# A change to a kernel

A Trainium2 kernel in raw Bass. Each change is traced through the code before it is run; then its result is given, and at the end why.

## The inputs

The reference program's inputs, by name, type and shape:

~~~text
x: float32 [16, 128, 512]
ctx_2048: float32 [16, 128, 512]
mask_BxS2_ik0: int32 [16, 128]
mask_Bx1xSxS2_ff0: float32 [16, 1, 128, 128]
L0_xattn_Wg: float32 [64, 128]
L0_xattn_bg: float32 [64]
L0_xattn_Wtheta: float32 [64, 128]
L0_xattn_btheta: float32 [64]
L0_xattn_Wphi: float32 [64, 128]
L0_xattn_bphi: float32 [64]
L0_xattn_Wz: float32 [128, 64]
L0_xattn_bz: float32 [128]
L0_xattn_gamma: float32 [128]
L0_xattn_beta: float32 [128]
L1_xattn_q_w: float32 [512, 512]
L1_xattn_q_b: float32 [512]
L1_xattn_kv_w: float32 [512, 1024]
L1_xattn_kv_b: float32 [1024]
L1_xattn_out_w: float32 [512, 512]
L1_xattn_out_b: float32 [512]
L1_xattn_postnorm_w: float32 [512]
L1_xattn_mlp_w1: float32 [512, 2048]
L1_xattn_mlp_b1: float32 [2048]
L1_xattn_mlp_w2: float32 [2048, 512]
L1_xattn_mlp_b2: float32 [512]
L2_xattn_ln1_w: float32 [512]
L2_xattn_ln1_b: float32 [512]
L2_xattn_ln2_w: float32 [512]
L2_xattn_ln2_b: float32 [512]
L2_xattn_maa_x: float32 [512]
L2_xattn_maa_w1: float32 [512, 160]
L2_xattn_maa_w2: float32 [5, 32, 512]
L2_xattn_maa_stack: float32 [1, 5, 512]
L2_xattn_time_decay: float32 [512]
L2_xattn_td_w1: float32 [512, 64]
L2_xattn_td_w2: float32 [64, 512]
L2_xattn_u: float32 [32, 16, 1]
L2_xattn_Wr: float32 [512, 512]
L2_xattn_Wk: float32 [512, 512]
L2_xattn_Wv: float32 [512, 512]
L2_xattn_Wg: float32 [512, 512]
L2_xattn_Wo: float32 [512, 512]
L2_xattn_gn_w: float32 [512]
L2_xattn_gn_b: float32 [512]
L2_xattn_ffn_maa_k: float32 [512]
L2_xattn_ffn_maa_r: float32 [512]
L2_xattn_Wfk: float32 [512, 512]
L2_xattn_Wfr: float32 [512, 512]
L2_xattn_Wfv: float32 [512, 512]
L3_xattn_Wq: float32 [512, 512]
L3_xattn_bq: float32 [512]
L3_xattn_Wk: float32 [512, 128]
L3_xattn_bk: float32 [128]
L3_xattn_Wv: float32 [512, 128]
L3_xattn_bv: float32 [128]
L3_xattn_Wo: float32 [512, 512]
L3_xattn_bo: float32 [512]
L3_xattn_gamma: float32 [512]
L3_xattn_beta: float32 [512]
~~~

## The kernel

This version passes the check below. Parts that the changes do not touch are left out, as marked.

~~~python
from contextlib import ExitStack
import concourse.bass as bass
from concourse import mybir
F32 = mybir.dt.float32
I32 = mybir.dt.int32
ALU = mybir.AluOpType
ACT = mybir.ActivationFunctionType
AX = mybir.AxisListType
B = 16
P = 128
D = 512
NC = D // P
# ... lines 13 to 31 left out
        self.ready, self.free, self.banks, self.per_batch = ready, free, banks, per_batch
# ... lines 33 to 37 left out
    def read(self, i, k):
        return i * self.per_batch + k + len(self.banks)
# ... lines 40 to 47 left out
class Steps:
# ... lines 49 to 52 left out
    def tick(self):
        self.n += 1
        assert self.n <= self.per_batch, "more steps than per_batch"
# ... lines 56 to 61 left out
def layer0(nc, a, PS, sem, C, cols, rows, rows1, ident, hsum, halfs, s_const, s_ident, bn_scale, bn_shift, l0_out,
           weights1, s_w1):
    with ExitStack() as ctx:
        def sb(name, shape, dt=F32):
            return ctx.enter_context(nc.sbuf_tensor(name, shape, dt))
# ... lines 67 to 92 left out
        rings = dict(tp=([4, 5], 2), g=([6], 1), f=([0, 1], 4), t=([2, 3], 4), o=([7], 2))
# ... lines 94 to 96 left out
        with nc.Block() as block:
            @block.sync
            def _(sp):
# ... lines 100 to 103 left out
                sp.dma_start(rows[:, :, :], a["rows"].unsqueeze(0).to_broadcast([P, len(ROWS) - ROWS1, D])).then_inc(s_const, 16)
                sp.dma_start(rows1[:, :, :], a["rows1"].unsqueeze(0).to_broadcast([P, ROWS1, D])).then_inc(s_const, 16)
# ... lines 106 to 110 left out
            def _(pool):
                nc.gpsimd.memset(ident[:, :], 0.0).then_inc(s_ident, 1)
                nc.gpsimd.memset(halfs[:, :], -0.5).then_inc(s_ident, 1)
# ... lines 114 to 119 left out
                nc.gpsimd.tensor_tensor(bnt[:, 1:2], bnt[:, 0:1], halfs[:, 0:1], ALU.pow).then_inc(s_bnv, 1)
# ... lines 121 to 194 left out
            def _(act):
                TP, G, F, O = (ring(k) for k in ("tp", "g", "f", "o"))
                act.wait_ge(s_const, 64)
                def theta_phi(i):
                    TP.begin(i)
                    for dst, bias in ((theta, "btheta"), (phi, "bphi")):
                        b = TP.next()
                        act.wait_ge(TP.ready, TP.count)
                        nc.scalar.activation(dst[:, :], PS[b][0:CI, :], ACT.Identity, bias=C(bias, 0, CI))\
# ... lines 204 to 210 left out
                def exps(i):
                    F.begin(i)
                    for c in range(NC):
                        b = F.next()
                        act.wait_ge(s_nmax, NC * i + c + 1)
                        nc.scalar.activation(probs[:, c, :], PS[b][:, :], ACT.Exp, bias=nmax[:, c:c + 1],
                                             accum_out=rsum[:, c:c + 1]).then_inc(F.free, 1)
                def copy_y(i):
# ... lines 219 to 221 left out
                    nc.scalar.activation(y[:, :], PS[b][0:CI, :], ACT.Identity, bias=C("bg", 0, CI)).then_inc(O.free, 1)
                def copy_z(i):
# ... lines 224 to 228 left out
                    nc.scalar.activation(wy[:, :], PS[b][:, :], ACT.Identity, bias=C("bz")).then_inc(O.free, 1)
# ... lines 230 to 249 left out
            def _(dve):
# ... lines 251 to 258 left out
                def normalise(i):
                    for c in range(NC):
                        dve.wait_ge(F.free, F.read(i, c + 1))
                        nc.vector.reciprocal(rinv[:, c:c + 1], rsum[:, c:c + 1]).then_inc(s_rinv, 1)
                        dve.wait_ge(s_rinv, NC * i + c + 1)
                        nc.vector.tensor_scalar(probs[:, c, :], probs[:, c, :], rinv[:, c:c + 1], None, ALU.mult)\
# ... lines 265 to 287 left out
                nc.vector.tensor_scalar(bnt[:, 0:1], mv[:, 1:2], 1e-5, None, ALU.add).then_inc(s_bnv, 1)
                dve.wait_ge(s_bnv, 3)
                nc.vector.tensor_scalar(bn_scale[:, :], bnt[:, 1:2], C("bn_gamma"), None, ALU.mult).then_inc(s_bnv, 1)
                dve.wait_ge(s_bnv, 4)
                nc.vector.tensor_scalar(bn_shift[:, :], mv[:, 0:1], bn_scale[:, :], -1.0, ALU.mult, ALU.mult)\
                    .then_inc(s_bnv, 1)
                dve.wait_ge(s_bnv, 5)
                nc.vector.tensor_scalar(bn_shift[:, :], bn_shift[:, :], C("bn_beta"), None, ALU.add).then_inc(s_bnv, 1)
                dve.wait_ge(s_bnv, 6)
def layer1(nc, a, PS, sem, C, R, cols_of, ident, halfs, bn_scale, bn_shift, l0_out, l1_out, weights):
# ... lines 298 to 307 left out
    with ExitStack() as ctx:
        def sb(name, shape, dt=F32):
            return ctx.enter_context(nc.sbuf_tensor(name, shape, dt))
# ... lines 311 to 328 left out
        sq = sb("squares", [P, D])
        ss = sb("sumsq", [P, 1])
        ms = sb("mean_square", [P, 1])
        rstd = sb("rstd1", [P, 1])
# ... lines 333 to 353 left out
        rings = dict(d=([0, 1], 2 * NG), a=([2, 3], 6), o=([4], 4), h=([5, 6], NF // 4), m=([7], 2))
# ... lines 355 to 357 left out
        with nc.Block() as block:
            @block.sync
            def _(sp):
                A, DR = ring("a"), ring("d")
                def load(i):
                    sp.dma_start(wyin[:, :], l0_out[i]).then_inc(s_in, 16)
                    sp.dma_start(xin[:, :], a["x"][i]).then_inc(s_in, 16)
                    sp.dma_start(maski[:, :], a["mask1"][i].unsqueeze(0).to_broadcast([P, P])).then_inc(s_mask, 16)
# ... lines 366 to 373 left out
            def _(pool):
# ... lines 375 to 377 left out
                def batch(i, first=False):
                    pool.wait_ge(s_bn, i + 1)
                    nc.gpsimd.tensor_tensor(lat[:, :], lat[:, :], xin[:, :], ALU.add).then_inc(s_lat, 1)
# ... lines 381 to 383 left out
                    nc.gpsimd.tensor_tensor(latb[:, :], lat[:, :], R("out_b"), ALU.add).then_inc(s_latb, 1)
                    if not first:
                        pool.wait_ge(M.free, M.read(i - 1, 2))
                    nc.gpsimd.tensor_tensor(latb2[:, :], lat[:, :], R("b2"), ALU.add).then_inc(s_latb2, 1)
                    pool.wait_ge(s_ms, i + 1)
                    nc.gpsimd.tensor_tensor(rstd[:, :], ms[:, :], halfs[:, 0:1], ALU.pow).then_inc(s_rstd, 1)
# ... lines 390 to 553 left out
            def _(act):
                DR, A, O, H, M = (ring(k) for k in "daohm")
                act.wait_ge(s_ones, 2)
                def batch_norm(i, first=False):
# ... lines 558 to 561 left out
                    nc.scalar.activation(lat[:, :], wyin[:, :], ACT.Identity, bias=bn_shift[:, :], scale=bn_scale[:, :])\
# ... lines 563 to 569 left out
                def copy_q(i):
                    b = A.next()
                    act.wait_ge(A.ready, A.count)
                    for c in range(NC):
                        ac = nc.scalar.activation(qT[:, c, :], PS[b][:, c * P:(c + 1) * P], ACT.Identity, bias=C("q_b", c))
                    ac.then_inc(A.free, 1)
                def copy_k(i):
                    for half in range(2):
                        b = A.next()
                        act.wait_ge(A.ready, A.count)
                        for e in range(2):
                            c = 2 * half + e
                            ac = nc.scalar.activation(kT[:, c, :], PS[b][:, e * 256:(e + 1) * 256], ACT.Identity,
                                                      bias=C("k_b", c))
# ... lines 584 to 590 left out
                def gelu(i, j):
# ... lines 592 to 595 left out
                    for f in range(4):
                        ac = nc.scalar.activation(gT[:, 4 * j + f, :], PS[b][:, f * P:(f + 1) * P], ACT.Gelu_apprx_tanh,
                                                  bias=C("b1", 4 * j + f))
                    ac.then_inc(H.free, 1)
                def exps(i, g):
                    act.wait_ge(DR.free, DR.read(i, score_job(g)))
                    for h in pair(g):
                        ac = nc.scalar.activation(probs[:, h, :], probs[:, h, :], ACT.Exp, bias=nmax[:, h:h + 1],
                                                  scale=-1.0)
                    ac.then_inc(s_exp, 1)
                def squares(i):
                    act.wait_ge(O.free, O.read(i, 4))
                    nc.scalar.activation(sq[:, :], ao[:, :], ACT.Square, accum_out=ss[:, :]).then_inc(s_ss, 1)
# ... lines 609 to 637 left out
            def _(dve):
                DR, O, M = (ring(k) for k in "dom")
                dve.wait_ge(s_ones, 2)
                def mask(i):
                    dve.wait_ge(s_mask, 16 * i + 16)
                    nc.vector.tensor_scalar(negm[:, 0:P], maski[:, :], 0.0, -NEG, ALU.is_equal, ALU.mult)\
                        .then_inc(s_negm, 1)
                    dve.wait_ge(s_negm, i + 1)
                def maxima(i, g):
# ... lines 647 to 649 left out
                    for e, h in enumerate(pair(g)):
                        mx = nc.vector.tensor_tensor_reduce(probs[:, h, :], PS[b][:, e * 256:(e + 1) * 256], negm[:, :],
                                                            -1.0 / D1, 3.0e38, ALU.add, ALU.min, nmax[:, h:h + 1])
# ... lines 653 to 658 left out
                def normalise(i, half):
# ... lines 660 to 663 left out
                    nc.vector.reciprocal(r, ps[:, :, D1]).then_inc(s_rinv, 1)
                    dve.wait_ge(s_rinv, 2 * i + half + 1)
                    nc.vector.tensor_tensor(attn[:, 256 * half:256 * half + 256].rearrange("p (h d) -> p h d", h=8),
                                            ps[:, :, 0:D1], r.unsqueeze(2).to_broadcast([P, 8, D1]), ALU.mult)\
                        .then_inc(O.free, 1)
                def copy_attnT(i):
                    b = O.next()
                    dve.wait_ge(O.ready, O.count)
                    nc.vector.tensor_tensor(attnT[:, :, :], PS[b][:, :].rearrange("p (c t) -> p c t", c=NC),
                                            cols_of("v_b").unsqueeze(2).to_broadcast([P, NC, P]), ALU.add)\
                        .then_inc(O.free, 1)
                def residual(i):
# ... lines 676 to 678 left out
                    nc.vector.tensor_tensor(ao[:, :], PS[b][:, :], latb[:, :], ALU.add).then_inc(O.free, 1)
                def rms_norm(i):
                    dve.wait_ge(s_ss, i + 1)
                    nc.vector.tensor_scalar(ms[:, :], ss[:, :], 1.0 / D, 1e-6, ALU.mult, ALU.add).then_inc(s_ms, 1)
                    dve.wait_ge(s_rstd, i + 1)
                    nc.vector.tensor_scalar(an[:, :], ao[:, :], rstd[:, :], None, ALU.mult).then_inc(s_an, 1)
                def copy_normed(i):
# ... lines 686 to 688 left out
                    nc.vector.tensor_tensor(nT[:, :, :], PS[b][:, :].rearrange("p (c t) -> p c t", c=NC),
                                            cols_of("post_w").unsqueeze(2).to_broadcast([P, NC, P]), ALU.mult)\
                        .then_inc(M.free, 1)
                def output(i):
# ... lines 693 to 696 left out
                    nc.vector.tensor_tensor(xo[:, :], PS[b][:, :], latb2[:, :], ALU.add).then_inc(M.free, 1)
# ... lines 698 to 723 left out
def layers23(nc, a, PS, sem, C, R, CS, ident, hsum, halfs, l1_out):
# ... lines 725 to 727 left out
    with ExitStack() as ctx:
        def sb(name, shape, dt=F32):
            return ctx.enter_context(nc.sbuf_tensor(name, shape, dt))
        def flat(t):
            return t[:, :, :].rearrange("p c t -> p (c t)")
# ... lines 733 to 739 left out
        Wv3 = sb("Wv3", [P, NC, KV3 * D3])
        spread = sb("spread", [P, JS, P])
        gather = sb("gather", [P, JS, P])
        blocks = sb("head_blocks", [P, 2, P])
        x = sb("x_in2", [P, D])
        row1 = sb("state_row1", [P, NC])
        st6 = sb("ln1_stats", [P, 6])
        mv = sb("ln1_mean_var", [P, 2])
        ve = sb("ln1_var_eps", [P, 1])
        rstd = sb("ln1_rstd", [P, 1])
        nx = sb("ln1_x", [P, D])
        xaT = sb("xaT", [P, NC, P + 1])
        sx = sb("shifted", [P, NC, P])
        z = sb("z", [P, NC, P])
        t5 = sb("t5", [P, NM - 1, P])
        t5b = sb("t5b", [P, P])
        xm = [sb(f"xm{f}", [P, NC, P]) for f in range(NM)]
        u1 = sb("u1", [P, P])
        kT = sb("kT2", [P, NC, P])
        rT = sb("rT2", [P, NC, P])
        vT = sb("vT2", [P, NC, P])
# ... lines 761 to 766 stand in the diff
        bonus = sb("bonus", [P, NC, P])
        kv = [sb(f"kv{q}", [P, NC, P]) for q in range(3)]
        state = [sb(f"states{q}", [P, NC, P]) for q in range(2)]
        rs = [sb(f"r_states{q}", [P, NC, P]) for q in range(2)]
        xcT = sb("xcT", [P, NC, P + 1])
        x1 = sb("x1", [P, D])
        st6b = sb("ln2_stats", [P, 6])
        mvb = sb("ln2_mean_var", [P, 2])
# ... lines 775 to 781 stand in the diff
        ctxT = sb("ctxT3", [P, NC, P])
        mask = sb("mask3", [P, P])
        x3T = sb("x3T", [P, NC, P])
        x3b = sb("x3_bo", [P, D])
        qT = sb("qT3", [P, G3, P])
        kS = sb("kT3", [P, P])
        kbd = sb("k_blocks", [P, KV3, P])
        v3 = sb("v3", [P, KV3 // 2, 2, V2])
        sc = [sb(f"scores{q}", [P, G3, P]) for q in range(3)]
        scT = [sb(f"probsT3_{q}", [P, G3, P]) for q in range(2)]
        nmax = sb("nmax3", [P, KV3, G3])
        rsum = sb("rsum3", [P, KV3, G3])
        rinv = sb("rinv3", [P, KV3, G3])
        rrep = sb("rinv3_repeated", [P, G3, KV3, D3])
        attn = sb("attn3", [P, G3, P])
        attnT = x3T
        y = rrep[:, :, :, :].rearrange("p a b d -> p (a b d)")
        lst6 = sb("ln3_stats", [P, 6])
        lmv = sb("ln3_mean_var", [P, 2])
        lve = sb("ln3_var_eps", [P, 1])
        lrstd = sb("ln3_rstd", [P, 1])
        out = sb("out3", [P, D])
        s_w2 = sem("l2_weights_loaded")
        s_w3 = sem("l3_weights_loaded")
        s_zero = sem("l23_zeros_made")
# ... lines 807 to 812 left out
        s_rstd1 = sem("p_ln1_rstd_ready")
# ... lines 814 to 824 left out
        s_grstd = sem("w_gn_rstd_ready")
        s_scaled = sem("w_gn_scaled")
# ... lines 827 to 829 left out
        s_rstd2 = sem("w_ln2_rstd_ready")
# ... lines 831 to 846 left out
        s_rstd3 = sem("a_ln_rstd_ready")
# ... lines 848 to 850 left out
        rings = dict(pd=([3], NM), pa=([4], 8), w=([0, 1], JS + 8), ad=([5], KV3 + 1), aa=([6], 4 + KV3))
        S = {k: (sem(f"{k}_psum_ready"), sem(f"{k}_psum_free")) for k in rings}
        J_XA, J_T5, J_U1, J_K, J_Z, J_R, J_V, J_G = range(1, 9)
        J_BONUS, J_MEAN = 1, JS + 2
        J_GVAR, J_WO, J_XC, J_FK, J_FR, J_FV = (J_MEAN + k for k in range(1, 7))
# ... lines 856 to 859 left out
        beside = {0: [("a_q",)], 1: [("p_xa",)], 2: [("a_kv",)], 3: [("p_shift",)], 4: [("p_t5",)],
                  5: [("a_score", 0)], 6: [("p_mix", 0), ("a_exp", 0)], 7: [("a_score", 1)],
                  8: [("p_mix", 1), ("a_turn", 0), ("a_exp", 1)], 9: [("a_score", 2)],
                  10: [("p_mix", 2), ("a_value", 0), ("a_turn", 1), ("a_exp", 2)], 11: [("a_score", 3)],
                  12: [("p_mix", 3), ("a_value", 1), ("a_turn", 2), ("a_exp", 3)], 13: [("a_score", 4)],
                  14: [("p_mix", 4), ("a_value", 2), ("a_turn", 3), ("a_exp", 4)]}
        ORDER = [("a_x",), ("p_ln1",), ("w_bonus",)]
        for j in range(JS + LAG):
            ORDER += [("w_step", j)] + beside.get(j, [])
        ORDER += [("p_u1",), ("a_score", 5), ("w_og",), ("a_exp", 5), ("p_k",), ("w_mean",), ("p_w",), ("a_value", 3),
                  ("a_turn", 4), ("w_var",), ("a_score", 6), ("p_r",), ("p_ruk",), ("w_scale",), ("w_gnorm",), ("a_exp", 6),
                  ("w_gate",), ("w_out",), ("a_value", 4), ("a_turn", 5), ("a_score", 7), ("p_v",), ("w_ln2",),
                  ("a_exp", 7), ("w_xc",), ("a_value", 5), ("a_turn", 6), ("p_g",), ("a_rinv",), ("w_fk",),
                  ("a_value", 6), ("a_turn", 7), ("w_fr",), ("p_gate",), ("a_value", 7), ("a_norm",), ("w_fv",),
                  ("a_out",), ("a_ln",), ("a_store",)]
        def steps(eng, segments, begin):
            def step(p, w, av):
                index = dict(p=p, w=w, a=av)
                for stage in "pwa":
                    if index[stage] is not None:
                        begin(stage, index[stage])
                for name, *k in ORDER:
                    if index[name[0]] is not None and name in segments:
                        segments[name](index[name[0]], *k)
            step(0, None, None)
            step(1, 0, None)
            with eng.Fori(2, B) as i:
                step(i, i - 1, i - 2)
            step(None, B - 1, B - 2)
            step(None, None, B - 1)
        with nc.Block() as block:
            @block.sync
            def _(sp):
# ... lines 893 to 895 left out
                def load_w(i):
                    sp.dma_start(s0[:, :, :], a["state"][i]).then_inc(s_inW, 16)
# ... lines 898 to 915 left out
                sp.dma_start(maa_w1[:, :, :], a["maa_w1"]).then_inc(s_w2, 16)
                sp.dma_start(maa_w2[:, :], a["maa_w2"][0:P]).then_inc(s_w2, 16)
                sp.dma_start(maa_w2b[:, :], a["maa_w2"][P:2 * P]).then_inc(s_w2, 16)
                sp.dma_start(td_w1[:, :, :], a["td_w1"]).then_inc(s_w2, 16)
                sp.dma_start(td_w2[:, :], a["td_w2"]).then_inc(s_w2, 16)
                for n in ("Wk", "Wr", "Wv", "Wg"):
                    sp.dma_start(W[n][:, :, :], a[n]).then_inc(s_w2, 16)
                load_w(0)
                reload_p(1)
                for t, n in ((spread, "spread"), (gather, "gather"), (blocks, "blocks"), (W["Wo"], "Wo"),
                             (W["Wfk"], "Wfk"), (W["Wfr"], "Wfr"), (W["Wfv"], "Wfv"), (W["Wq3"], "Wq3"),
                             (Wk3, "Wk3"), (Wv3, "Wv3"), (W["Wo3"], "Wo3")):
                    sp.dma_start(t[:, :, :], a[n]).then_inc(s_w3, 16)
                load_a(0)
                reload_w(1)
                with sp.Fori(2, B) as i:
                    reload_p(i)
                    reload_a(i - 1)
                    reload_w(i)
                reload_a(B - 1)
            @block.gpsimd
            def _(pool):
# ... lines 938 to 946 stand in the diff
                        pool.wait_ge(s_z, i)
# ... lines 948 to 954 stand in the diff
                        .then_inc(s_xm, 1)
                def w_step(i, j):
                    if not 1 <= j <= JS:
                        return
                    j -= 1
                    pool.wait_ge(s_scan, JS * i + j + 1)
                    if j >= 2:
                        pool.wait_ge(s_sum, JS * i + j - 1)
                    nc.gpsimd.tensor_tensor(rs[j % 2][:, :, :], state[j % 2][:, :, :], rT[:, :, :], ALU.mult)\
                        .then_inc(s_prod, 1)
                def w_var(i):
                    pool.wait_ge(WR.free, WR.read(i, J_GVAR))
                    power(flat(gvar), flat(gvar), D).then_inc(s_grstd, 1)
                def w_out(i):
                    pool.wait_ge(s_inW, 48 * i + 48)
# ... lines 970 to 976 stand in the diff
                def a_kv(i):
                    pool.wait_ge(AA.free, AA.read(i, J3_KV))
                    nc.gpsimd.tensor_tensor(kbd[:, :, :], kS[:, :].unsqueeze(1).to_broadcast([P, KV3, P]),
                                            hsum[:, :].unsqueeze(2).to_broadcast([P, KV3, P]), ALU.mult)\
                        .then_inc(s_kbd, 1)
                def a_norm(i):
                    pool.wait_ge(s_rinv, i + 1)
                    pool.sem_inc(s_hold, 1)
                    nc.gpsimd.tensor_copy(rrep[:, :, :, :], rinv[:, :, :].rearrange("p g c -> p c g").unsqueeze(3)
# ... lines 986 to 993 stand in the diff
                for k in rings:
                    pe.sem_inc(S[k][1], len(rings[k][0]))
                pe.sem_inc(s_og, 1)
                pe.sem_inc(s_attn, 1)
                PD, PA, WR, AD, AA = (ring(k) for k in ("pd", "pa", "w", "ad", "aa"))
                def begin(stage, i):
                    for r in dict(p=(PD, PA), w=(WR,), a=(AD, AA))[stage]:
                        r.begin(i)
                    if stage == "w" and isinstance(i, int) and i == 0:
                        pe.wait_ge(s_w3, 16 * 11)
                def turn4(r, src):
                    b = r.next()
                    pe.wait_ge(r.free, r.count)
                    for c in range(NC):
                        mm = nc.tensor.transpose(PS[b][:, c * P:(c + 1) * P], src[:, c * P:(c + 1) * P], ident[:, :])
                    mm.then_inc(r.ready, 1)
                def channel_major(r, w, xT):
                    b = r.next()
                    pe.wait_ge(r.free, r.count)
                    for m in range(NC):
                        for c in range(NC):
                            mm = nc.tensor.matmul(PS[b][:, m * P:(m + 1) * P], w[:, c, m * P:(m + 1) * P], xT[:, c, :],
# ... lines 1016 to 1023 left out
                def over_head(r, k, src):
                    b = r.next()
                    pe.wait_ge(r.free, r.count)
                    nc.tensor.matmul(PS[b][:, :], blocks[:, k, :], flat(src), start=True, stop=True).then_inc(r.ready, 1)
# ... lines 1028 to 1040 left out
                def p_mix(i, f):
# ... lines 1042 to 1068 left out
                def w_bonus(i):
                    pe.wait_ge(s_ruk, i + 1)
                    over_head(WR, 0, ruk)
                def w_step(i, j):
                    if j < JS:
                        b = WR.next()
                        pe.wait_ge(WR.free, WR.count)
                        nc.tensor.matmul(PS[b][:, :], spread[:, j, :], flat(vT), start=True, stop=True).then_inc(WR.ready, 1)
                    if j >= LAG:
# ... lines 1078 to 1081 left out
                        nc.tensor.matmul(PS[OSUM][:, :], gather[:, j, :], flat(rs[j % 2]), start=(j == 0), stop=(j == JS - 1))\
                            .then_inc(s_sum, 1)
                def w_mean(i):
                    pe.wait_ge(s_og, i + 2)
                    over_head(WR, 1, og)
                def w_var(i):
                    pe.wait_ge(s_sq, i + 1)
                    over_head(WR, 1, sq)
                def w_out(i):
                    pe.wait_ge(s_gated, i + 1)
                    token_major(WR, W["Wo"], gated)
                def w_xc(i):
                    pe.wait_ge(s_nx2, i + 1)
                    turn4(WR, nx2)
                def w_fk(i):
                    pe.wait_ge(s_xk2, i + 1)
                    channel_major(WR, W["Wfk"], xk2)
                def w_fr(i):
# ... lines 1100 to 1104 left out
                def a_x(i):
                    pe.wait_ge(s_x3, i + 1)
                    turn4(AA, x3)
                def a_q(i):
# ... lines 1109 to 1126 left out
                    mm.then_inc(AD.ready, 1)
                def a_turn(i, u):
                    pe.wait_ge(s_exp, KV3 * i + u + 1)
                    turn4(AA, flat(sc[u % 3]))
                def a_value(i, u):
                    if u == 0:
                        pe.wait_ge(s_attn, i + 1)
                    pe.wait_ge(AA.free, AA.read(i, J3_KV + 1 + u))
                    nc.tensor.matmul(PS[OAV][V2 * (u // 2):V2 * (u // 2 + 1), :], v3[:, u // 2, u % 2, :], flat(scT[u % 2]),
                                     start=(u % 2 == 0), stop=(u % 2 == 1)).then_inc(s_av, 1)
                def a_norm(i):
                    pe.wait_ge(s_rrep, i + 1)
                    turn4(AA, y)
                def a_out(i):
                    pe.wait_ge(s_attnT, i + 1)
                    token_major(AD, W["Wo3"], attnT)
                pe.wait_ge(s_w2, 16 * 9)
                steps(pe, dict(p_xa=p_xa, p_t5=p_t5, p_mix=p_mix, p_u1=p_u1, p_w=p_w, p_k=projected(0, "Wk"),
                               p_r=projected(3, "Wr"), p_v=projected(2, "Wv"), p_g=projected(4, "Wg"),
                               w_bonus=w_bonus, w_step=w_step, w_mean=w_mean, w_var=w_var, w_out=w_out, w_xc=w_xc,
                               w_fk=w_fk, w_fr=w_fr, w_fv=w_fv, a_x=a_x, a_q=a_q, a_kv=a_kv, a_score=a_score,
                               a_turn=a_turn, a_value=a_value, a_norm=a_norm, a_out=a_out), begin)
# ... lines 1149 to 1155 stand in the diff
                    return ps[:, :].rearrange("p (c t) -> p c t", c=NC)
                def next_bank(r):
                    b = r.next()
                    act.wait_ge(r.ready, r.count)
                    return PS[b]
                def later(i):
                    return not isinstance(i, int) or i > 0
                def scaled(dst, ps, w, b, free):
                    for c in range(NC):
                        ac = nc.scalar.activation(dst[:, c, 1:P + 1], ps[:, c * P:(c + 1) * P], ACT.Identity,
                                                  bias=C(b, c), scale=C(w, c))
                    ac.then_inc(free, 1)
                def p_xa(i):
                    ps = next_bank(PA)
                    if later(i):
                        act.wait_ge(s_xm, NM * i)
                    scaled(xaT, ps, "ln1_w", "ln1_b", PA.free)
                def p_t5(i):
                    ps = next_bank(PA)
                    if later(i):
                        act.wait_ge(PD.ready, PD.written(i - 1, NM))
                    for f in range(NM - 1):
# ... lines 1178 to 1180 left out
                def p_u1(i):
                    ps = next_bank(PA)
                    nc.scalar.activation(u1[0:DD, :], ps[0:DD, 0:P], ACT.Tanh).then_inc(PA.free, 1)
                def p_w(i):
                    ps = next_bank(PA)
                    for c in range(NC):
                        ac = nc.scalar.activation(z[:, c, :], ps[:, c * P:(c + 1) * P], ACT.Exp, bias=C("decay", c))
# ... lines 1188 to 1190 left out
                        act.wait_ge(s_scan, JS * i)
                    nc.scalar.activation(wS[:, :, 1:P], z[:, :, 0:P - 1], ACT.Exp, scale=-1.0).then_inc(s_wS, 1)
                def p_k(i):
                    ps = next_bank(PA)
                    if later(i):
                        act.wait_ge(s_scan, JS * i)
                    nc.scalar.activation(kT[:, :, :], c4(ps), ACT.Copy).then_inc(PA.free, 1)
                def p_r(i):
                    ps = next_bank(PA)
                    if later(i):
                        act.wait_ge(s_prod, JS * i)
                    nc.scalar.activation(rT[:, :, :], c4(ps), ACT.Copy).then_inc(PA.free, 1)
                def p_v(i):
                    ps = next_bank(PA)
                    nc.scalar.activation(vT[:, :, :], c4(ps), ACT.Copy).then_inc(PA.free, 1)
                def p_g(i):
                    ps = next_bank(PA)
                    nc.scalar.activation(z[:, :, :], c4(ps), ACT.Tanh, scale=0.5)
                    if later(i):
                        act.wait_ge(s_gated, i)
                    nc.scalar.activation(g[:, :, :], c4(ps), ACT.Copy).then_inc(PA.free, 1)
                def w_mean(i):
                    WR.n += 1 + JS + 1
                    act.wait_ge(WR.free, WR.read(i, J_MEAN))
                    nc.scalar.activation(sq[:, :, :], dev[:, :, :], ACT.Square).then_inc(s_sq, 1)
                def w_gnorm(i):
                    WR.n += 2
                    act.wait_ge(s_scaled, i + 1)
                    for c in range(NC):
                        ac = nc.scalar.activation(dev[:, c, :], dev[:, c, :], ACT.Identity, bias=C("gn_b", c), scale=C("gn_w", c))
                    ac.then_inc(s_gnorm, 1)
                def w_xc(i):
                    scaled(xcT, next_bank(WR), "ln2_w", "ln2_b", WR.free)
                def w_fk(i):
                    nc.scalar.activation(kk[:, :, :], c4(next_bank(WR)), ACT.Relu).then_inc(WR.free, 1)
                    act.wait_ge(WR.free, WR.read(i, J_FK))
                    nc.scalar.activation(kk[:, :, :], kk[:, :, :], ACT.Square).then_inc(s_kk, 1)
                def w_fr(i):
                    nc.scalar.activation(sig, next_bank(WR)[:, :], ACT.Tanh, scale=0.5).then_inc(WR.free, 1)
                def a_x(i):
                    nc.scalar.activation(x3T[:, :, :], c4(next_bank(AA)), ACT.Copy).then_inc(AA.free, 1)
                def a_q(i):
                    ps = next_bank(AA)
                    for c in range(G3):
                        ac = nc.scalar.activation(qT[:, c, :], ps[:, c * P:(c + 1) * P], ACT.Identity, bias=C("bq3", c))
                    ac.then_inc(AA.free, 1)
                def a_kv(i):
                    ps = next_bank(AA)
                    nc.scalar.activation(kS[:, :], ps[:, 0:P], ACT.Identity, bias=C("bk3"))
                    vals = ps[:, P:2 * P].rearrange("p (g two d) -> p g two d", two=2, d=D3)
                    nc.scalar.activation(v3[:, :, 0, 0:D3], vals[:, :, 0, :], ACT.Copy)
                    nc.scalar.activation(v3[:, :, 1, D3:V2], vals[:, :, 1, :], ACT.Copy).then_inc(AA.free, 1)
                def a_exp(i, u):
                    act.wait_ge(s_max, KV3 * i + u + 1)
                    for c in range(G3):
                        s = sc[u % 3][:, c, :]
                        ac = nc.scalar.activation(s, s, ACT.Exp, bias=nmax[:, u, c:c + 1], accum_out=rsum[:, u, c:c + 1])
                    ac.then_inc(s_exp, 1)
                def a_turn(i, u):
                    ps = next_bank(AA)
                    if u >= 2:
                        act.wait_ge(s_av, KV3 * i + u - 1)
                    nc.scalar.activation(scT[u % 2][:, :, :], c4(ps), ACT.Copy).then_inc(AA.free, 1)
                def a_norm(i):
                    nc.scalar.activation(attn[:, :, :], c4(next_bank(AA)), ACT.Copy).then_inc(AA.free, 1)
                    act.wait_ge(s_attn, i + 2)
                    nc.scalar.activation(attnT[:, :, :], attn[:, :, :], ACT.Identity, bias=C("bv3")).then_inc(s_attnT, 1)
                def a_out(i):
                    act.wait_ge(s_out, i + 1)
                    act.dma_start(a["out"][i], out[:, :]).then_inc(s_store, 16)
                steps(act, dict(p_xa=p_xa, p_t5=p_t5, p_u1=p_u1, p_w=p_w, p_k=p_k, p_r=p_r, p_v=p_v, p_g=p_g,
                                w_mean=w_mean, w_gnorm=w_gnorm, w_xc=w_xc, w_fk=w_fk, w_fr=w_fr, a_x=a_x, a_q=a_q,
                                a_kv=a_kv, a_exp=a_exp, a_turn=a_turn, a_norm=a_norm, a_store=a_out), begin)
                act.wait_ge(s_store, 16 * (B + 1))
            @block.vector
            def _(dve):
                PD, PA, WR, AD, AA = (ring(k) for k in ("pd", "pa", "w", "ad", "aa"))
                E = dict(p=Steps(4), w=Steps(3), a=Steps(4))
                dve.sem_inc(s_store, 16)
                def begin(stage, i):
                    for r in dict(p=(PD,), w=(WR,), a=(AD,))[stage]:
                        r.begin(i)
                    E[stage].begin(i)
                def next_bank(r):
                    b = r.next()
                    dve.wait_ge(r.ready, r.count)
                    return PS[b]
                def c4(ps):
                    return ps[:, :].rearrange("p (c t) -> p c t", c=NC)
                def layer_norm_stats(src, t6, tmv, tve, eps, steps, s_step, s_var):
                    nc.vector.bn_stats(t6[:, :], src).then_inc(s_step, steps.tick())
                    dve.wait_ge(s_step, steps.now)
                    dve.sem_inc(s_hold, 1)
                    nc.vector.bn_aggr(tmv[:, :], t6[:, :]).then_inc(s_step, steps.tick())
                    dve.wait_ge(s_step, steps.now)
                    nc.vector.tensor_scalar(tve[:, :], tmv[:, 1:2], eps, None, ALU.add).then_inc(s_var, 1)
                def p_ln1(i):
                    dve.wait_ge(s_inP, 32 * i + 32)
                    layer_norm_stats(x[:, :], st6, mv, ve, 1e-5, E["p"], s_dveP, s_var1)
                def p_xa(i):
                    dve.wait_ge(s_rstd1, i + 1)
                    nc.vector.tensor_scalar(nx[:, :], x[:, :], mv[:, 0:1], rstd[:, :], ALU.subtract, ALU.mult)\
                        .then_inc(s_nx1, 1)
                def p_shift(i):
# ... lines 1295 to 1299 left out
                    for c in range(NC):
                        v_ = nc.vector.scalar_tensor_tensor(out=z[:, c, :], in0=sx[:, c, :], scalar=C("maa_x", c),
                                                            in1=xaT[:, c, 1:P + 1], op0=ALU.mult, op1=ALU.add)
                    v_.then_inc(s_z, 1)
                def p_mix(i, f):
                    ps = next_bank(PD)
                    for c in range(NC):
                        v_ = nc.vector.scalar_tensor_tensor(out=xm[f][:, c, :], in0=ps[:, c * P:(c + 1) * P],
                                                            scalar=C("maa_stack", f * NC + c), in1=sx[:, c, :],
                                                            op0=ALU.add, op1=ALU.mult)
                    v_.then_inc(PD.free, 1)
                def p_ruk(i):
                    dve.wait_ge(PA.free, PA.read(i, J_R))
                    for c in range(NC):
                        v_ = nc.vector.scalar_tensor_tensor(out=ruk[:, c, :], in0=kT[:, c, :], scalar=C("u", c),
                                                            in1=rT[:, c, :], op0=ALU.mult, op1=ALU.mult)
                    v_.then_inc(s_ruk, 1)
                def p_gate(i):
                    dve.wait_ge(PA.free, PA.read(i, J_G))
                    nc.vector.scalar_tensor_tensor(out=g[:, :, :], in0=z[:, :, :], scalar=1.0, in1=g[:, :, :],
                                                   op0=ALU.add, op1=ALU.mult).then_inc(s_dveP, E["p"].tick())
                    E["p"].end()
                def w_bonus(i):
                    ps = next_bank(WR)
                    dve.wait_ge(PA.free, PA.read(i, J_V))
                    nc.vector.tensor_tensor(bonus[:, :, :], c4(ps), vT[:, :, :], ALU.mult).then_inc(WR.free, 1)
                    dve.wait_ge(s_wS, i + 1)
                    dve.wait_ge(s_inW, 48 * i + 48)
                def w_step(i, j):
                    if j < JS:
                        if j >= 3:
                            dve.wait_ge(s_scan, JS * i + j - 2)
                        nc.vector.tensor_copy(kv[j % 3][:, :, 0], s0[:, :, j])
                        ps = next_bank(WR)
                        nc.vector.tensor_tensor(kv[j % 3][:, :, 1:P], c4(ps)[:, :, 0:P - 1], kT[:, :, 0:P - 1], ALU.mult)\
                            .then_inc(WR.free, 1)
                    if 1 <= j <= JS:
                        j -= 1
                        if j >= 2:
                            dve.wait_ge(s_prod, JS * i + j - 1)
                        dve.wait_ge(WR.free, WR.read(i, J_BONUS + 1 + j))
                        nc.vector.tensor_tensor_scan(flat(state[j % 2]), flat(wS), flat(kv[j % 3]), 0.0,
                                                     ALU.mult, ALU.add).then_inc(s_scan, 1)
                def w_og(i):
                    dve.wait_ge(s_sum, JS * i + JS)
                    nc.vector.tensor_tensor(og[:, :, :], c4(PS[OSUM]), bonus[:, :, :], ALU.add).then_inc(s_og, 1)
                def w_mean(i):
                    ps = next_bank(WR)
                    dve.wait_ge(s_og, i + 2)
                    nc.vector.tensor_tensor(dev[:, :, :], og[:, :, :], c4(ps), ALU.subtract).then_inc(WR.free, 1)
                def w_var(i):
# ... lines 1351 to 1357 stand in the diff
                                                   op0=ALU.mult, op1=ALU.mult).then_inc(s_gated, 1)
                def w_out(i):
                    nc.vector.tensor_tensor(x1[:, :], next_bank(WR)[:, :], xres[:, :], ALU.add).then_inc(WR.free, 1)
                    dve.wait_ge(WR.free, WR.read(i, J_WO))
                    layer_norm_stats(x1[:, :], st6b, mvb, veb, 1e-5, E["w"], s_dveW, s_var2)
                def w_ln2(i):
                    dve.wait_ge(s_rstd2, i + 1)
                    nc.vector.tensor_scalar(nx2, x1[:, :], mvb[:, 0:1], rstdb[:, :], ALU.subtract, ALU.mult)\
                        .then_inc(s_nx2, 1)
                def w_xc(i):
                    dve.wait_ge(WR.free, WR.read(i, J_XC))
                    dve.wait_ge(s_first2, i + 1)
                    nc.vector.tensor_tensor(sx2[:, :, :], xcT[:, :, 0:P], xcT[:, :, 1:P + 1], ALU.subtract)\
                        .then_inc(s_dveW, E["w"].tick())
                    dve.wait_ge(s_dveW, E["w"].now)
                    for dst, name, done in ((xk2, "ffn_k", s_xk2), (xr2, "ffn_r", s_xr2)):
                        for c in range(NC):
                            v_ = nc.vector.scalar_tensor_tensor(out=dst[:, c, :], in0=sx2[:, c, :], scalar=C(name, c),
                                                                in1=xcT[:, c, 1:P + 1], op0=ALU.mult, op1=ALU.add)
                        v_.then_inc(done, 1)
                    E["w"].end()
                def w_fv(i):
                    WR.n += 3
                    ps = next_bank(WR)
                    dve.wait_ge(WR.free, WR.read(i, J_FR))
                    nc.vector.scalar_tensor_tensor(out=sig, in0=sig, scalar=1.0, in1=ps[:, :],
                                                   op0=ALU.add, op1=ALU.mult).then_inc(WR.free, 1)
# ... lines 1385 to 1388 left out
                    nc.vector.scalar_tensor_tensor(out=x3[:, :], in0=sig, scalar=0.5, in1=x1[:, :],
                                                   op0=ALU.mult, op1=ALU.add).then_inc(s_x3, 1)
                def later(i):
                    return not isinstance(i, int) or i > 0
                def a_score(i, u):
                    ps = next_bank(AD)
# ... lines 1395 to 1397 left out
                    nc.vector.scalar_tensor_tensor(out=s[:, :, :], in0=c4(ps), scalar=0.25,
                                                   in1=mask[:, :].unsqueeze(1).to_broadcast([P, G3, P]),
                                                   op0=ALU.mult, op1=ALU.add).then_inc(AD.free, 1)
                    dve.wait_ge(AD.free, AD.read(i, u + 1))
                    nc.vector.tensor_reduce(nmax[:, u, :], s[:, :, :], AX.X, ALU.max, negate=True).then_inc(s_max, 1)
                def a_rinv(i):
                    dve.wait_ge(s_exp, KV3 * i + KV3)
                    nc.vector.reciprocal(rinv[:, :, :], rsum[:, :, :]).then_inc(s_rinv, 1)
                def a_norm(i):
                    dve.wait_ge(s_av, KV3 * i + KV3)
                    dve.wait_ge(AA.free, AA.read(i, J3_RINV))
                    nc.vector.tensor_tensor(attn[:, :, :], c4(PS[OAV]), attn[:, :, :], ALU.mult).then_inc(s_attn, 1)
                def a_out(i):
                    ps = next_bank(AD)
                    dve.wait_ge(s_x3b, i + 1)
                    nc.vector.tensor_tensor(y, ps[:, :], x3b[:, :], ALU.add).then_inc(AD.free, 1)
                    dve.wait_ge(AD.free, AD.read(i, J3_WO))
                    layer_norm_stats(y, lst6, lmv, lve, 1e-6, E["a"], s_dveA, s_var3)
                def a_ln(i):
                    dve.wait_ge(s_rstd3, i + 1)
                    nc.vector.tensor_scalar(y, y, lmv[:, 0:1], lrstd[:, :], ALU.subtract, ALU.mult)\
                        .then_inc(s_dveA, E["a"].tick())
                    dve.wait_ge(s_dveA, E["a"].now)
                    dve.wait_ge(s_store, 16 * i + 16)
                    nc.vector.tensor_tensor(out[:, :], y, R("gamma3"), ALU.mult).then_inc(s_dveA, E["a"].tick())
                    dve.wait_ge(s_dveA, E["a"].now)
# ... lines 1424 to 1430 stand in the diff
    ctx = ExitStack()
    with ctx:
        def sb(name, shape, dt=F32):
            return ctx.enter_context(nc.sbuf_tensor(name, shape, dt))
        def sem(name):
            return ctx.enter_context(nc.semaphore(name))
        PS = [ctx.enter_context(nc.psum_tensor(f"bank{k}", [P, 512], F32)) for k in range(8)]
        cols = sb("cols", [P, NCOLS])
        rows = sb("rows", [P, len(ROWS) - ROWS1, D])
        ident = sb("ident", [P, P])
        hsum = sb("hsum", [P, HC])
        halfs = sb("halfs", [P, H2])
        at, col = 0, {}
        for name, n in COLS:
            col[name] = (at, n)
            at += n
        def C(name, k=0, parts=P):
            return cols[0:parts, col[name][0] + k:col[name][0] + k + 1]
        def CS(name):
            return cols[:, col[name][0]:col[name][0] + col[name][1]]
        def R(name):
            k = ROWS.index(name)
# ... lines 1453 to 1471 left out
        layer0(nc, a, PS, sem, C, cols, rows, rows1, ident, hsum, halfs, s_const, s_ident, bn_scale, bn_shift,
               l0_out, (q_w, k_w, v_w, out_w, mlp_w1, mlp_w2), s_w1)
        layer1(nc, a, PS, sem, C, R, CS, ident, halfs, bn_scale, bn_shift, l0_out, l1_out,
               (q_w, k_w, v_w, out_w, mlp_w1, mlp_w2))
        w1_scope.close()
        layers23(nc, a, PS, sem, C, R, CS, ident, hsum, halfs, l1_out)
def _layout(v):
# ... lines 1479 to 1497 left out
    state = f["ctx_2048"]
    o["state"] = state[:, 2:2 + D2].reshape(B, NC, P, D2).transpose(0, 2, 1, 3)
    o["row0"] = state[:, 0].reshape(B, NC, P).transpose(0, 2, 1)
    o["row1"] = state[:, 1].reshape(B, NC, P).transpose(0, 2, 1)
# ... lines 1502 to 1521 left out
    vec = dict(btheta=l0("btheta"), bphi=l0("bphi"), bg=l0("bg"), bz=l0("bz"), bn_gamma=l0("gamma"),
# ... lines 1523 to 1529 left out
    row = dict(out_b=l1("out_b"), b2=l1("mlp_b2"), bo3=l3("bo"),
# ... lines 1531 to 1552 left out
~~~

## The check

Each version is built for the chip and then run in the instruction-level simulator with its race detector on. The run must end, and the outputs must be finite and agree with the reference within bounds. A version can fail by a data race, a semaphore race, a deadlock, NaN or inf, wrong values, a read of memory that it has not written, or a refusal by the build. The simulator fills memory that was never written with NaN and refuses most reads of bytes that still belong to an earlier tile.

## Change 1, to the kernel above

~~~diff
--- before.py
+++ after.py
@@ -761,6 +761,7 @@
         wS = sb("w_shifted", [P, NC, P])
         ruk = sb("ruk", [P, NC, P])
         g = sb("g2", [P, NC, P])
+        eps5 = sb("eps5", [P, 1])
         xres = sb("x_res2", [P, D])
         s0 = sb("state0", [P, NC, D2])
         row0 = sb("state_row0", [P, NC])
@@ -775,7 +776,7 @@
         veb = sb("ln2_var_eps", [P, 1])
         rstdb = sb("ln2_rstd", [P, 1])
         x3 = sb("x3", [P, D])
-        og, dev, sq, gvar = state[0], state[1], kv[0], kv[1]
+        og, dev, sq, gstd, grstd = state[0], state[1], kv[0], kv[1], kv[2]
         gated = rs[0]
         nx2 = flat(rs[1])
         sx2, xk2, xr2, kk, sig = kv[0], kv[1], state[0], state[1], flat(bonus)
@@ -938,9 +939,9 @@
                 PD, PA, WR, AA = ring("pd"), ring("pa"), ring("w"), ring("aa")
                 for t in (t5[:, :, :], t5b[:, :], u1[:, :], wS[:, :, 0:1], v3[:, :, :, :]):
                     nc.gpsimd.memset(t, 0.0).then_inc(s_zero, 1)
-                def power(dst, src, n):
-                    return nc.gpsimd.tensor_tensor(dst, src, halfs[:, 0:1].to_broadcast([P, n]) if n > 1 else halfs[:, 0:1],
-                                                   ALU.pow)
+                nc.gpsimd.memset(eps5[:, :], 1e-5).then_inc(s_zero, 1)
+                def power(dst, src):
+                    return nc.gpsimd.tensor_tensor(dst, src, halfs[:, 0:1], ALU.pow)
                 def p_ln1(i):
                     pool.wait_ge(s_inP, 32 * i + 32)
                     if not isinstance(i, int) or i > 0:
@@ -948,7 +949,7 @@
                     pool.sem_inc(s_hold, 1)
                     nc.gpsimd.tensor_copy(xaT[:, :, 0], row1[:, :]).then_inc(s_first1, 1)
                     pool.wait_ge(s_var1, i + 1)
-                    power(rstd[:, :], ve[:, :], 1).then_inc(s_rstd1, 1)
+                    power(rstd[:, :], ve[:, :]).then_inc(s_rstd1, 1)
                 def p_mix(i, f):
                     pool.wait_ge(PD.free, PD.read(i, f + 1))
                     nc.gpsimd.tensor_tensor(xm[f][:, :, :], xm[f][:, :, :], xaT[:, :, 1:P + 1], ALU.add)\
@@ -970,7 +971,7 @@
                     pool.sem_inc(s_hold, 1)
                     nc.gpsimd.tensor_copy(xcT[:, :, 0], row0[:, :]).then_inc(s_first2, 1)
                     pool.wait_ge(s_var2, i + 1)
-                    power(rstdb[:, :], veb[:, :], 1).then_inc(s_rstd2, 1)
+                    power(rstdb[:, :], veb[:, :]).then_inc(s_rstd2, 1)
                 def a_x(i):
                     pool.wait_ge(s_x3, i + 1)
                     nc.gpsimd.tensor_tensor(x3b[:, :], x3[:, :], R("bo3"), ALU.add).then_inc(s_x3b, 1)
@@ -986,8 +987,8 @@
                                           .to_broadcast([P, G3, KV3, D3])).then_inc(s_rrep, 1)
                 def a_out(i):
                     pool.wait_ge(s_var3, i + 1)
-                    power(lrstd[:, :], lve[:, :], 1).then_inc(s_rstd3, 1)
-                steps(pool, dict(p_ln1=p_ln1, p_mix=p_mix, w_step=w_step, w_var=w_var, w_out=w_out, a_x=a_x,
+                    power(lrstd[:, :], lve[:, :]).then_inc(s_rstd3, 1)
+                steps(pool, dict(p_ln1=p_ln1, p_mix=p_mix, w_step=w_step, w_out=w_out, a_x=a_x,
                                  a_kv=a_kv, a_norm=a_norm, a_out=a_out), lambda stage, i: None)
             @block.tensor
             def _(pe):
@@ -1149,7 +1150,7 @@
             @block.scalar
             def _(act):
                 PD, PA, WR, AA = ring("pd"), ring("pa"), ring("w"), ring("aa")
-                act.wait_ge(s_zero, 5)
+                act.wait_ge(s_zero, 6)
                 def begin(stage, i):
                     dict(p=PA, w=WR, a=AA)[stage].begin(i)
                 def c4(ps):
@@ -1351,7 +1352,7 @@
                     nc.vector.tensor_scalar(flat(gvar), next_bank(WR)[:, :], 1e-5, None, ALU.add).then_inc(WR.free, 1)
                 def w_scale(i):
                     dve.wait_ge(s_grstd, i + 1)
-                    nc.vector.tensor_tensor(dev[:, :, :], dev[:, :, :], gvar[:, :, :], ALU.mult).then_inc(s_scaled, 1)
+                    nc.vector.tensor_tensor(dev[:, :, :], dev[:, :, :], grstd[:, :, :], ALU.mult).then_inc(s_scaled, 1)
                 def w_gate(i):
                     dve.wait_ge(s_gnorm, i + 1)
                     nc.vector.scalar_tensor_tensor(out=gated[:, :, :], in0=dev[:, :, :], scalar=0.5, in1=g[:, :, :],
@@ -1424,7 +1425,7 @@
                     nc.vector.tensor_tensor(out[:, :], out[:, :], R("beta3"), ALU.add).then_inc(s_out, 1)
                     E["a"].end()
                 steps(dve, dict(p_ln1=p_ln1, p_xa=p_xa, p_shift=p_shift, p_mix=p_mix, p_ruk=p_ruk, p_gate=p_gate,
-                                w_bonus=w_bonus, w_step=w_step, w_og=w_og, w_mean=w_mean, w_var=w_var,
+                                w_bonus=w_bonus, w_step=w_step, w_og=w_og, w_mean=w_mean,
                                 w_scale=w_scale, w_gate=w_gate, w_out=w_out, w_ln2=w_ln2, w_xc=w_xc, w_fv=w_fv,
                                 a_score=a_score, a_rinv=a_rinv, a_norm=a_norm, a_out=a_out, a_ln=a_ln), begin)
 def program(nc, a):
~~~

### Trace

1. The hunks in order.
 - 761: adds SBUF tile `eps5`, shape [P, 1].
 - 775: `og, dev, sq, gstd, grstd` now name state[0], state[1], kv[0], kv[1], kv[2]. The name `gvar` is no longer bound.
 - 938: adds `memset(eps5, 1e-5)` with an increment of s_zero. `power` loses its `n` argument and broadcast.
 - 948, 970, 986: three `power` calls drop the `1` (rstd/ve, rstdb/veb, lrstd/lve). `w_var` leaves the gpsimd `steps` dict.
 - 1149: the scalar wait on s_zero goes from 5 to 6.
 - 1351: `w_scale` reads `grstd` where it read `gvar`.
 - 1424: `w_var` leaves the vector `steps` dict.

2. `eps5`. It adds 4 bytes of payload per partition. No printed line reads it, so the tile is written and idle. A memset of [P, 1] on gpsimd in SBUF is legal.

3. s_zero. The loop gives five increments (t5, t5b, u1, wS column, v3) and the new memset gives the sixth. `act.wait_ge(s_zero, 6)` is therefore reachable, and six is the full total, so it covers all six memsets. Other waits on s_zero, if any, stand in omitted lines and nothing is claimed about them.

4. `power`. Each printed call that still runs has [P, 1] source and destination, and `halfs[:, 0:1]` is [P, 1] too. Before the change, n = 1 chose exactly that operand. The three rstd results are unchanged. All operands lie in SBUF, so the rule in the Trainium skill's PSUM page that GpSimd cannot access PSUM is not touched.

5. Does the unbound `gvar` break the build? The old `def w_var` bodies on gpsimd (`power(flat(gvar), flat(gvar), D)`) and on vector (`tensor_scalar(flat(gvar), next_bank(WR)...`) are not removed by the diff. They name `gvar`, and the gpsimd one passes three arguments to a two-argument `power`. Python resolves both only at a call. `step` calls only where `name in segments`, and both dicts have lost the entry. The bodies never run, so no NameError or TypeError arises from them.

6. Who now does the variance job? The printed ORDER still holds `("w_var",)`.
 - Tensor: its dict still has `w_var=w_var`, which waits `s_sq >= i + 1` and runs `over_head(WR, 1, sq)` into a ring bank.
 - Vector: it no longer has the segment, so the bank is not read and `WR.free` gets no increment for J_GVAR.
 - GpSimd: it no longer has the segment, so no pow.
 - Scalar: its dict lists w_mean, w_gnorm, w_xc, w_fk and w_fr, with no w_var.
 
 Could a scalar `w_var` have been added in lines not shown? The hunk headers answer this. The offset is +1 at 1149→1150 and still +1 at 1351→1352, and the dict line is printed unchanged. Nothing was added on scalar.

7. The semaphores of the removed block. The gpsimd `w_var` held `power(...).then_inc(s_grstd, 1)`, the only printed increment of s_grstd. The vector `w_var` held `.then_inc(WR.free, 1)` on job J_GVAR. The wait that goes with s_grstd remains, because the vector `w_scale` is still in the dict and begins `dve.wait_ge(s_grstd, i + 1)`.

8. Running the first w batch by hand. `step(0, None, None)` runs p only, so w_scale is skipped. `step(1, 0, None)` calls the w segments with i = 0.
 - Vector: w_bonus takes job 1, the w_step trips take jobs 2 to JS + 1, then w_og, then w_mean takes job JS + 2 and increments `WR.free`.
 - Scalar: w_mean waits for that free value, squares dev into sq, and s_sq becomes 1.
 - Tensor: w_var takes job JS + 3. Its two-bank ring needs job JS + 1 freed, and the last w_step did that. The matmul goes through and `WR.ready` rises.
 - Vector: it passes w_var with nothing to do, runs p_ruk, and reaches w_scale with `wait_ge(s_grstd, 1)`. The value of s_grstd is 0.

 Could some initial `sem_inc` supply the 1? The printed initial increments cover each ring's free semaphore, s_og, s_attn and s_store. s_grstd never had a spare increment in the passing version's logic either. It was w_var's result that made `i + 1` equal 1 at i = 0. The diff adds no increment of it anywhere.

9. What the stalled wait blocks. The vector queue is in order, so nothing after w_scale runs on it.
 - Scalar: w_gnorm waits `s_scaled >= 1`, which only w_scale increments, so scalar stops.
 - Vector: w_gate would have waited on s_gnorm and raised s_gated, but it is never reached.
 - Tensor: w_out waits `s_gated >= 1` and stops.
 - GpSimd: w_out waits `s_var2 >= 1`, which comes from the vector `w_out`, so it stops.
 
 No engine left running holds an instruction that increments s_grstd. The stall is permanent and does not depend on the schedule.

10. The remaining places, behind that stall.
 - `w_scale` would multiply dev by kv[2], which holds the last scan input written to that slot and not an inverse deviation. Nothing writes kv[2] under the name grstd. That would be wrong values.
 - The vector ring index would be one low. `w_out` would take job JS + 3 instead of J_WO = JS + 4, so it would read the variance bank, and its wait `WR.read(i, J_WO)` would count a free that its own increment does not reach.
 - Per batch the vector and scalar sides together would free one bank fewer than the tensor side takes, a second stall.
 
 None of these is met before step 8's wait.

11. Is there an earlier fault of another kind? Up to w_scale at i = 0, the vector, gpsimd and scalar instructions are those of the passing code minus w_var, plus one memset into a private tile and the scalar wait on s_zero going from 5 to 6. The tensor write of job JS + 3 goes to a bank freed by its earlier reader, and with w_var gone nothing reads that bank before the stall. kv[1], formerly written as gvar, now has two writers fewer. No new race appears. The ring class is partly left out, so whether its `begin` asserts on a short count cannot be read. Such an assertion could turn this into a build refusal.

12. Weighing. The certain fault is the orphaned `dve.wait_ge(s_grstd, i + 1)` in `w_scale`, met in the first w batch on every schedule. The wrong operand kv[2] and the shifted ring index rank behind it because they are unreachable. The forecast is a deadlock, with vector waiting on s_grstd and scalar, tensor and gpsimd waiting behind vector.

Verdict before the run: it deadlocks (chance of passing: 2 in 100).

### Result

The version deadlocked.

~~~text
DeadlockException: Deadlock detected!
simulate(): machine quiescent with 22 timeline(s) still parked — deadlock:
  core 0 I-1736: parked on SemWait { wait: SyncWait { sync_type: semaphore, id: 177, ant_name: Some("w_ln2_var_ready"), wait_mode: sem_ge_imm, wait_value: Some(1), wait_reg: None }, receive_overhead_ns: 0 }
  core 0 I-1878: parked on SemWait { wait: SyncWait { sync_type: semaphore, id: 177, ant_name: Some("w_ln2_var_ready"), wait_mode: sem_ge_imm, wait_value: Some(1), wait_reg: None }, receive_overhead_ns: 35 }
  core 0 I-2397: parked on SemWait { wait: SyncWait { sync_type: semaphore, id: 176, ant_name: Some("w_gated_ready"), wait_mode: sem_ge_imm, wait_value: Some(1), wait_reg: None }, receive_overhead_ns: 12 }
  core 0 I-3547: parked on SemWait { wait: SyncWait { sync_type: semaphore, id: 174, ant_name: Some("w_gn_scaled"), wait_mode: sem_ge_imm, wait_value: Some(1), wait_reg: None }, receive_overhead_ns: 8 }
[cut]
~~~

## Trying a fix

Steps 7 to 9 found it: I-3547 waits for `w_gn_scaled` at 1, behind `w_scale`'s unfed `s_grstd` wait, whose own line lies in the cut. The repair must supply a scalar `w_var` writing `gstd`, a vector reciprocal into `grstd`, and both engines' ring counts (step 10).

~~~diff
--- before.py
+++ after.py
@@ -1215,6 +1215,8 @@
                     act.wait_ge(WR.free, WR.read(i, J_MEAN))
                     nc.scalar.activation(sq[:, :, :], dev[:, :, :], ACT.Square).then_inc(s_sq, 1)
+                def w_var(i):
+                    nc.scalar.activation(flat(gstd), next_bank(WR)[:, :], ACT.Sqrt, bias=eps5[:, :]).then_inc(WR.free, 1)
                 def w_gnorm(i):
-                    WR.n += 2
+                    WR.n += 1
                     act.wait_ge(s_scaled, i + 1)
                     for c in range(NC):
@@ -1261,5 +1263,5 @@
                     act.dma_start(a["out"][i], out[:, :]).then_inc(s_store, 16)
                 steps(act, dict(p_xa=p_xa, p_t5=p_t5, p_u1=p_u1, p_w=p_w, p_k=p_k, p_r=p_r, p_v=p_v, p_g=p_g,
-                                w_mean=w_mean, w_gnorm=w_gnorm, w_xc=w_xc, w_fk=w_fk, w_fr=w_fr, a_x=a_x, a_q=a_q,
+                                w_mean=w_mean, w_var=w_var, w_gnorm=w_gnorm, w_xc=w_xc, w_fk=w_fk, w_fr=w_fr, a_x=a_x, a_q=a_q,
                                 a_kv=a_kv, a_exp=a_exp, a_turn=a_turn, a_norm=a_norm, a_store=a_out), begin)
                 act.wait_ge(s_store, 16 * (B + 1))
@@ -1352,4 +1354,7 @@
                     nc.vector.tensor_scalar(flat(gvar), next_bank(WR)[:, :], 1e-5, None, ALU.add).then_inc(WR.free, 1)
                 def w_scale(i):
+                    WR.n += 1
+                    dve.wait_ge(WR.free, WR.read(i, J_GVAR))
+                    nc.vector.reciprocal(grstd[:, :, :], gstd[:, :, :]).then_inc(s_grstd, 1)
                     dve.wait_ge(s_grstd, i + 1)
                     nc.vector.tensor_tensor(dev[:, :, :], dev[:, :, :], grstd[:, :, :], ALU.mult).then_inc(s_scaled, 1)
~~~

Scalar takes job J_GVAR, frees its bank and leaves the deviation in `gstd`; vector inverts it, raises `s_grstd` and skips that job. Scalar reaches `w_xc` at J_XC and vector reaches `w_out` at J_WO. The scans of kv[1] and kv[2] end before `w_og` passes its `s_sum` wait, so overwriting both is ordered. The risks left are the accuracy of `ACT.Sqrt` and the unprinted ring code; both look small. Chance of passing: 90 in 100.

The patched version passed the check.

The run confirms the cause: with `s_grstd` fed and the job counts restored, the program ends with values within bounds. Nothing ran on a chip, and no run tested an edit alone. The patch cures the fault, adds no order beyond the data's own and gives up no part of the change. The uncalled `w_var` bodies on gpsimd and vector still name the unbound `gvar` and should be deleted.

## Why change 1 failed

The deciding rule is from the code: a wait for at least a count passes only if the increments that can run without it bring the semaphore to that count. Before the change the gpsimd `w_var` gave `s_grstd` its increment once a batch, and the vector `w_var` advanced the ring by the job that `w_out` relies on. A chip would hang as well, as the Trainium skill's page on debugging hangs lists unsatisfiable semaphore waits (not run).

The trace in hindsight. The forecast was right. Steps 7 and 8 decided it, and step 9's scalar, tensor and gpsimd waits agree with the message.

Step 8's remark that `s_grstd` had no spare increment in the passing logic, and step 11's doubt about the ring's `begin`, rest on left-out lines; the result settles that the program was built and stalled in simulation. Step 10's further faults were not run. The patched version has none of them: it writes kv[2] as `grstd` by `reciprocal`, restores the job count with `WR.n += 1`, and frees the `J_GVAR` bank from scalar.

To carry over. When a change takes a segment out of an engine's `steps` dict, list every increment its body held and every ring job it took. For each wait or job number that still counts on one of them, here `s_grstd` and the jobs behind `WR.free`, find what now supplies it.
